# A change to a kernel

A Trainium2 kernel in Tile for eight cores. Each change is traced through the code before it is run; then its result is given, and at the end why.

## The inputs

From the reference program:

~~~python
kernel_name = 'mk_conv_preact_d2_conv_nchw256_d11418'
~~~

The reference program's inputs, by name, type and shape, before any split over the cores:

~~~text
x: bfloat16 [16, 256, 128, 128]
L0_conv_w1: bfloat16 [256, 256]
L0_conv_b1: bfloat16 [256]
L0_conv_w2: bfloat16 [256, 256]
L0_conv_b2: bfloat16 [256]
L1_conv_attn_w1: bfloat16 [64, 256]
L1_conv_attn_w2: bfloat16 [256, 64]
L1_conv_refine_w: bfloat16 [256, 1, 3, 3]
L1_conv_refine_b: bfloat16 [256]
~~~

## The kernel

This version passes the check below. Parts that the changes do not touch are left out, as marked.

~~~python
import numpy as np
import concourse.bass as bass
from concourse import mybir
from concourse.libnrt import get_dma_mask_from_physical, ArmIdentity
F32 = mybir.dt.float32
BF16 = mybir.dt.bfloat16
ACT = mybir.ActivationFunctionType
OP = mybir.AluOpType
ENG = mybir.EngineType
NB = 16
NLAND = 3
EPS = 1e-5
def input_shard_spec():
    return {}
def _arms(n=128):
    return {int(ArmIdentity(k, n=n).logical): ArmIdentity(k, n=n).pa for k in range(n)}
class Plan:
    HOP = 0.15
    def __init__(self, slots):
        self.tasks, self.slots = [], slots
    def add(self, name, eng, dur, fn, deps=(), prio=0, take=None, give=None):
        t = dict(name=name, eng=eng, dur=dur, fn=fn, prio=prio, take=take, give=give, n=len(self.tasks))
        t["deps"] = [d if isinstance(d, tuple) else (d, 0.0) for d in deps if d is not None]
        self.tasks.append(t)
        return t
    def order(self):
        free = {}
        slots = {k: [0.0] * n for k, n in self.slots.items()}
        users = {}
        for t in self.tasks:
            if t["give"] is not None:
                users[t["give"]["n"]] = users.get(t["give"]["n"], 0) + 1
        waiting = {t["n"]: len(t["deps"]) for t in self.tasks}
        after = {}
# ... lines 35 to 39 left out
        while ready:
# ... lines 41 to 56 left out
            t["start"], t["end"] = at, at + t["dur"]
            free[t["eng"]] = t["end"]
            if t["take"]:
                s = slots[t["take"]]
                s.remove(min(s))
            if t["give"] is not None:
                n = t["give"]["n"]
                users[n] -= 1
                last[n] = max(last.get(n, 0.0), t["end"])
                if not users[n]:
                    slots[t["give"]["take"]].append(last[n])
            out.append(t)
            for w in after.get(t["n"], ()):
# ... lines 70 to 72 left out
        assert len(out) == len(self.tasks), [t["name"] for t in self.tasks if "end" not in t][:8]
        out.sort(key=lambda t: (t["start"], t["n"]))
        return out
def kernel(tc, ins, outs):
    nc = tc.nc
    x, out = ins["x"], outs[0]
    xv = x.rearrange("b (h p) r w -> b p h r w", p=128)
    ov = out.rearrange(
        "b (h i c) (k j r) w -> b h j c k i (r w)", h=2, i=4, c=32, k=8, j=4, r=4
    )
    pid = nc.sync.partition_id()
    P = 128
    pidx = np.arange(P)
    table = np.concatenate(
        [
            (pidx[:, None] // 8 == pidx[None, :] // 8) / 8.0,
            (pidx[:, None] % 32 == pidx[None, :] % 32) / 64.0,
            (pidx[:, None] % 32 == pidx[None, :] % 32) * 1.0,
            (pidx[:, None] // 8 == pidx[None, :] // 8) / (8.0 * 16384),
            np.eye(P),
            (pidx[:, None] % 32 == np.arange(32)[None, :]) * 1.0,
            (pidx[:, None] // 32 == np.arange(4)[None, :]) * 1.0,
        ],
        axis=1,
# ... lines 97 to 111 left out
    ):
        nc.scalar.preload_act_table_set("natural_log_exp_and_others")
        kt = cp.tile([P, table.shape[1]], F32, name="kt")
        et = cp.tile([P, 4], F32, name="et")
        w1n = cp.tile([P, 2, 256], BF16, name="w1n")
        w2n = cp.tile([P, 2, 256], BF16, name="w2n")
        a1n = cp.tile([64, 256], BF16, name="a1n")
        a2n = cp.tile([P, 2, 64], BF16, name="a2n")
        bb = cp.tile([P, 2, 2], BF16, name="bb")
        rw = cp.tile([P, 2, 9], BF16, name="rw")
        xt = {}
        def load(b):
            t = xp.tile([P, 2, 18, 128], BF16, name="xt")
            xt[b] = t
            nc.sync.dma_start(out=t[:, :, 1:17, :], in_=xv[b, :, :, bass.ds(pid * 16, 16), :])
            nc.sync.dma_start(out=t[:, :, 0:1, :], in_=xv[b, :, :, bass.ds((pid * 16 + 127) % 128, 1), :])
            nc.sync.dma_start(out=t[:, :, 17:18, :], in_=xv[b, :, :, bass.ds((pid * 16 + 16) % 128, 1), :])
# ... lines 129 to 140 left out
        idb = cp.tile([P, P], BF16, name="idb")
        d32 = cp.tile([P, 32], BF16, name="d32")
        nc.vector.tensor_copy(idb[:], I128)
        nc.vector.tensor_copy(d32[:], D32)
        w1T = cp.tile([P, 2, 256], BF16, name="w1T")
        w2T = cp.tile([P, 2, 256], BF16, name="w2T")
        a1T = cp.tile([P, 2, 64], F32, name="a1T")
        a2T = cp.tile([64, 2, 128], F32, name="a2T")
        for wn, wT in ((w1n, w1T), (w2n, w2T)):
            for kh in range(2):
                ps = pp.tile([P, 512], F32, name="sm")
# ... lines 152 to 160 left out
        ps = pp.tile([P, 512], F32, name="sm")
        for kh in range(2):
            nc.tensor.matmul(ps[:, kh * 64 : kh * 64 + 64], lhsT=a1n[:, kh * 128 : kh * 128 + 128], rhs=idb[0:64, 0:64], start=True, stop=True)
        nc.vector.tensor_copy(a1T[:].rearrange("p a b -> p (a b)"), ps[:, 0:128])
        ps = pp.tile([P, 512], F32, name="sm")
        for oh in range(2):
            nc.tensor.matmul(ps[0:64, oh * 128 : oh * 128 + 128], lhsT=a2n[:, oh, :], rhs=idb[:], start=True, stop=True)
        nc.vector.tensor_copy(a2T[:].rearrange("p a b -> p (a b)"), ps[0:64, 0:256])
        wd = cp.tile([P, 2, 9, 32], BF16, name="wd")
        rwf = cp.tile([P, 2, 9], F32, name="rwf")
        nc.vector.tensor_copy(rwf[:], rw[:])
        for h in range(2):
            for t in range(9):
                nc.vector.tensor_scalar(wd[:, h, t, :], d32[:], rwf[:, h, t : t + 1], None, op0=OP.mult)
        bf = cp.tile([P, 2, 2], F32, name="bf")
        nc.vector.tensor_copy(bf[:], bb[:])
        zeros = cp.tile([P, 36], F32, name="zeros")
        nc.vector.memset(zeros[:], 0.0)
        FS = [6, 8, 8, 64]
        exch = [[cp.tile([P, 8, FS[s]], F32, name=f"ex{s}_{q}") for q in range(2)] for s in range(4)]
        own = [[cp.tile([P, FS[s]], F32, name=f"own{s}_{q}") for q in range(2)] for s in range(4)]
        for q in range(2):
            nc.vector.memset(own[0][q][:], 1.0)
        land = [cp.tile([P, 8, 4, 512], BF16, name=f"land{q}") for q in range(NLAND)]
        crx = [cp.tile([P, 8, 1], F32, name=f"crx{q}") for q in range(NLAND)]
        cro = [cp.tile([P, 1], F32, name=f"cro{q}") for q in range(NLAND)]
        outs_shared = [e[:] for s in exch for e in s] + [t[:] for t in land] + [t[:] for t in crx]
        order = tc.manual_schedule(engines={ENG.PE, ENG.DVE, ENG.Activation, ENG.Pool, ENG.SP})
        with (
            tc.collective(replica_groups=[list(range(8))], shared_outs=outs_shared, sems=8 + 2 * NLAND) as cc,
            order,
        ):
            landsem = cc.sems[8 : 8 + NLAND]
            credsem = cc.sems[8 + NLAND :]
            V, G_, A_ = nc.vector, nc.gpsimd, nc.scalar
            plan = Plan({"mm": 3, "sm": 2})
            EXCH, XY = 5.0, mybir.AxisListType.XY
            S = {}
            T = {}
            def exchange(s, b):
                q = b % 2
                sem = cc.sems[2 * s + q]
                inc = cc.remote_dma_broadcast_einops(
                    exch[s][q][:], own[s][q][:], remote_sem=sem, repeat="R p f -> S p R f"
                )
                cc.wait_inc(sem, inc, acquire=[exch[s][q][:]])
            def small(b, name, w):
                S[name, b] = sp.tile([P] + list(w), F32, name=name)
                return S[name, b]
            def rsqrt(dst, src):
                A_.activation(dst, src, ACT.Ln)
                A_.activation(dst, dst, ACT.Exp, scale=-0.5)
            def psum(pool, key):
                if pool == "mm":
                    S[key] = mp.tile([P, 2, 512], F32, name="mm")
                else:
                    S[key] = pp.tile([P, 512], F32, name="sm")
                return S[key]
            def task(key, eng, dur, fn, deps=(), lag=0.0, **kw):
                b = key[1]
                def go():
                    with nc.named_scope(f"{key[0][0].upper()}{b}"):
                        fn()
                deps = [d if isinstance(d[-1], float) else (d, 0.0) for d in deps if d is not None]
                deps = [(T[d], lat) for d, lat in deps if d[1] >= 0]
                if "give" in kw:
                    kw["give"] = T[kw["give"]]
                T[key] = plan.add(key, eng, dur, go, deps, prio=b + lag, **kw)
            def stage_a(b):
                t = xt
                for h in range(2):
                    for n in range(4):
                        def f(h=h, n=n):
                            if (h, n) == (0, 0):
                                S["st", b] = sp.tile([P, 2, 4, 6], F32, name="st0")
                            V.bn_stats(S["st", b][:, h, n, :], xt[b][:, h, 1 + 4 * n : 5 + 4 * n, :].rearrange("p r w -> p (r w)"))
                        task(("a_bn", b, h, n), "DVE", 0.6, f, [(("ld", b), 6.0)])
                    def f(h=h):
                        V.bn_aggr(own[0][b % 2][:, 3 * h + 1 : 3 * h + 3], S["st", b][:, h].rearrange("p a b -> p (a b)"))
                    task(("a_ag", b, h), "DVE", 0.1, f, [(("a_bn", b, h, 3), 0.15), ("c_1", b - 2)])
                task(("a_x", b), "Pool", 0.1, lambda: exchange(0, b), [("a_ag", b, 0), ("a_ag", b, 1)])
            def fold_tasks(b, st, wT, scale, mean, bias, first, sc_task, prev_conv):
                def f_ml():
                    ml = S["ml" + st, b] = sp.tile([P, 2, 2], BF16, name="ml" + st)
                    G_.tensor_copy(ml[:, :, 0], mean())
                    G_.tensor_tensor(ml[:, :, 1], mean(), ml[:, :, 0], op=OP.subtract)
                task((st + "_ml", b), "Pool", 0.3, f_ml, [first])
                def f_ws():
                    ws = S["ws" + st, b] = sp.tile([P, 2, 256], BF16, name="ws" + st, bufs=1)
                    for kh in range(2):
                        V.tensor_scalar(ws[:, kh, :], wT[:, kh, :], scale()[:, kh : kh + 1], None, op0=OP.mult)
                task((st + "_ws", b), "DVE", 0.3, f_ws, [sc_task] + prev_conv, lag=-0.5)
                def f_bp():
                    ps = psum("sm", ("bp" + st, b))
                    ws, ml = S["ws" + st, b], S["ml" + st, b]
                    for oh in range(2):
                        for kh in range(2):
                            nc.tensor.matmul(
                                ps[:, 2 * oh : 2 * oh + 2],
                                lhsT=ws[:, kh, oh * 128 : oh * 128 + 128],
                                rhs=ml[:, kh, :],
                                start=(kh == 0),
                                stop=(kh == 1),
                            )
                task((st + "_bp", b), "PE", 0.25, f_bp, [(st + "_ws", b), (st + "_ml", b)], lag=-0.5, take="sm")
                def f_bs():
                    bs = small(b, "bs" + st, [2])
                    pv = S["bp" + st, b][:, 0:4].rearrange("p (o l) -> p o l", l=2)
                    V.tensor_tensor(bs[:], bias, pv[:, :, 0], op=OP.subtract)
                    V.tensor_tensor(bs[:], bs[:], pv[:, :, 1], op=OP.subtract)
                task((st + "_bs", b), "DVE", 0.2, f_bs, [(st + "_bp", b)], lag=-0.5, give=(st + "_bp", b))
            def conv_unit(b, st, src, oh, u):
                def f():
                    ps = psum("mm", ("mm" + st, b, oh, u))
                    ws = S["ws" + st, b]
                    for kh in range(2):
                        for q in range(2):
                            r0 = 1 + 8 * u + 4 * q
                            nc.tensor.matmul(
                                ps[:, q, :],
                                lhsT=ws[:, kh, oh * 128 : oh * 128 + 128],
                                rhs=src()[:, kh, r0 : r0 + 4, :],
                                start=(kh == 0),
                                stop=(kh == 1),
                            )
                return f
            def conv_halo(b, st, src, oh):
                def f():
                    ps = psum("sm", ("sm" + st, b, oh))
                    ws = S["ws" + st, b]
                    for kh in range(2):
                        nc.tensor.matmul(
                            ps[:, 0:256],
                            lhsT=ws[:, kh, oh * 128 : oh * 128 + 128],
                            rhs=src()[:, kh, 0:18:17, :],
                            start=(kh == 0),
                            stop=(kh == 1),
                        )
                return f
            def stage_b(b):
                def f1():
                    mv = S["mv", b] = sp.tile([P, 2, 2], F32, name="mv0", bufs=4)
                    for h in range(2):
                        V.bn_aggr(mv[:, h, :], exch[0][b % 2][:, :, 3 * h : 3 * h + 3])
                    mean, var = mv[:, :, 0], mv[:, :, 1]
                    e4 = small(b, "e40", [4])
                    V.tensor_copy(e4[:, 0:2], mean)
                    V.tensor_tensor(e4[:, 2:4], mean, mean, op=OP.mult)
                    V.tensor_tensor(e4[:, 2:4], e4[:, 2:4], var, op=OP.add)
                task(("b_1", b), "DVE", 0.7, f1, [(("a_x", b), EXCH)], lag=-0.5)
                def f2():
                    ps = psum("sm", ("bg", b))
                    nc.tensor.matmul(ps[:, 0:4], lhsT=G, rhs=S["e40", b][:], start=True, stop=True)
                task(("b_2", b), "PE", 0.1, f2, [("b_1", b)], lag=-0.5, take="sm")
                def f3():
                    g4 = small(b, "g40", [4])
                    V.tensor_copy(g4[:], S["bg", b][:, 0:4])
                    sq = small(b, "sq0", [2])
                    V.tensor_tensor(sq[:], g4[:, 0:2], g4[:, 0:2], op=OP.mult)
                    V.tensor_tensor(sq[:], g4[:, 2:4], sq[:], op=OP.subtract)
                    sc = small(b, "sc0", [2])
                    V.tensor_scalar(sc[:], sq[:], EPS, EPS * EPS, op0=OP.mult, op1=OP.add)
                    V.tensor_tensor(sc[:], sc[:], S["mv", b][:, :, 1], op=OP.add)
                task(("b_3", b), "DVE", 0.7, f3, [("b_2", b)], lag=-0.5, give=("b_2", b))
                task(("b_4", b), "ACT", 0.4, lambda: rsqrt(S["sc0", b][:], S["sc0", b][:]), [("b_3", b)], lag=-0.5)
                fold_tasks(
                    b, "b", w1T, lambda: S["sc0", b], lambda: S["mv", b][:, :, 0], bf[:, 0, :], ("b_1", b), ("b_4", b),
                    [("b_pe", b - 1, 1, 1), ("b_hp", b - 1, 1)],
                )
                for oh in range(2):
                    for u in range(2):
                        free = [("c_pe", b - 1, 1, 1), ("c_hp", b - 1, 1)]
                        task(("b_pe", b, oh, u), "PE", 1.06, conv_unit(b, "b", lambda: xt[b], oh, u), [("b_bp", b)] + free, take="mm")
                        def f(oh=oh, u=u):
                            if (oh, u) == (0, 0):
                                S["ht", b] = wp.tile([P, 2, 18, 128], BF16, name="ht")
                            n = 2 * oh + u
                            A_.activation(
                                S["ht", b][:, oh, 1 + 8 * u : 9 + 8 * u, :].rearrange("p r w -> p (r w)"),
                                S["mmb", b, oh, u][:].rearrange("p a b -> p (a b)"),
                                ACT.Relu,
                                bias=S["bsb", b][:, oh : oh + 1],
                                accum_out=own[1][b % 2][:, n : n + 1],
                            )
                        task(("b_ev", b, oh, u), "ACT", 1.12, f, [("b_pe", b, oh, u), ("b_bs", b)] + free, give=("b_pe", b, oh, u))
                        def f(oh=oh, u=u):
                            n = 2 * oh + u
                            d = S["ht", b][:, oh, 1 + 8 * u : 9 + 8 * u, :].rearrange("p r w -> p (r w)")
                            jk = wp.tile([P, 1024], BF16, name="junk")
                            V.scalar_tensor_tensor(
                                jk[:], d, 1.0, d, op0=OP.mult, op1=OP.mult, accum_out=own[1][b % 2][:, 4 + n : 5 + n]
                            )
                        task(("b_sq", b, oh, u), "DVE", 1.15, f, [("b_ev", b, oh, u), ("d_1", b - 2)])
                    task(("b_hp", b, oh), "PE", 0.28, conv_halo(b, "b", lambda: xt[b], oh), [("b_bp", b), ("c_hp", b - 1, 1), ("b_pe", b, oh, 1)], lag=0.1, take="sm")
                    def f(oh=oh):
                        pv = S["smb", b, oh][:, 0:256].rearrange("p (r w) -> p r w", r=2)
                        A_.activation(S["ht", b][:, oh, 0:18:17, :], pv, ACT.Relu, bias=S["bsb", b][:, oh : oh + 1])
                    task(("b_he", b, oh), "ACT", 0.37, f, [("b_hp", b, oh), ("b_bs", b), ("b_ev", b, 0, 0)], lag=0.1, give=("b_hp", b, oh))
                task(("b_x", b), "Pool", 0.1, lambda: exchange(1, b), [("b_sq", b, oh, u) for oh in range(2) for u in range(2)])
            def gather_sums(s, b, name):
                rd = small(b, name, [2, 2])
                v = exch[s][b % 2][:].rearrange("p k (s o u) -> p (s o) k u", s=2, u=2)
                V.tensor_reduce(rd[:].rearrange("p a b -> p (a b)"), v, axis=XY, op=OP.add)
                return rd
            def stage_c(b):
                def f1():
                    rd = gather_sums(1, b, "rd1")
                    mv = small(b, "mv1", [2, 2])
                    V.tensor_scalar(mv[:], rd[:], 1.0 / 16384, None, op0=OP.mult)
                    sc = small(b, "sc1", [2])
                    V.tensor_tensor(sc[:], mv[:, 0, :], mv[:, 0, :], op=OP.mult)
                    V.tensor_tensor(sc[:], mv[:, 1, :], sc[:], op=OP.subtract)
                    V.tensor_scalar(sc[:], sc[:], 0.0, EPS, op0=OP.max, op1=OP.add)
                task(("c_1", b), "DVE", 0.7, f1, [(("b_x", b), EXCH)], lag=-0.5)
                task(("c_2", b), "ACT", 0.4, lambda: rsqrt(S["sc1", b][:], S["sc1", b][:]), [("c_1", b)], lag=-0.5)
                fold_tasks(
                    b, "c", w2T, lambda: S["sc1", b], lambda: S["mv1", b][:, 0, :], bf[:, 1, :], ("c_1", b), ("c_2", b),
                    [("c_pe", b - 1, 1, 1), ("c_hp", b - 1, 1)],
                )
                for oh in range(2):
                    for u in range(2):
                        free = [("f_pe", b - 2, 1, 1)]
                        need = [("c_bp", b), ("b_ev", b, 1, 1)] + free
                        task(("c_pe", b, oh, u), "PE", 1.06, conv_unit(b, "c", lambda: S["ht", b], oh, u), need, take="mm")
                        def f(oh=oh, u=u):
                            if (oh, u) == (0, 0):
                                S["x1", b] = wp.tile([P, 2, 18, 132], BF16, name="x1", bufs=2)
                            n = 2 * oh + u
                            A_.activation(
                                S["x1", b][:, oh, 1 + 8 * u : 9 + 8 * u, 2:130],
                                S["mmc", b, oh, u][:].rearrange("p a (r w) -> p (a r) w", w=128),
                                ACT.Relu,
                                bias=S["bsc", b][:, oh : oh + 1],
                                accum_out=own[2][b % 2][:, n : n + 1],
                            )
                        task(("c_ev", b, oh, u), "ACT", 1.12, f, [("c_pe", b, oh, u), ("c_bs", b)] + free, give=("c_pe", b, oh, u))
                        on_pool = oh == 0
                        def f(oh=oh, u=u, eng=G_ if on_pool else V):
                            r = slice(1 + 8 * u, 9 + 8 * u)
                            d = S["x1", b][:, oh, r, 2:130]
                            eng.tensor_tensor(d, d, xt[b][:, oh, r, :], op=OP.add)
                        task(("c_ad", b, oh, u), "Pool" if on_pool else "DVE", 2.0 if on_pool else 0.6, f, [("c_ev", b, oh, u)])
                        on_act = oh == 0
                        def f(oh=oh, u=u, on_act=on_act):
                            n = 2 * oh + u
                            d = S["x1", b][:, oh, 1 + 8 * u : 9 + 8 * u, 2:130]
                            o = own[2][b % 2][:, 4 + n : 5 + n]
                            jk = wp.tile([P, 1024], BF16, name="junka" if on_act else "junk")
                            jv = jk[:].rearrange("p (r w) -> p r w", w=128)
                            if on_act:
                                A_.activation(jv, d, ACT.Square, accum_out=o)
                            else:
                                V.scalar_tensor_tensor(jv, d, 1.0, d, op0=OP.mult, op1=OP.mult, accum_out=o)
                        task(("c_sq", b, oh, u), "ACT" if on_act else "DVE", 1.15, f, [("c_ad", b, oh, u)])
                    task(("c_hp", b, oh), "PE", 0.28, conv_halo(b, "c", lambda: S["ht", b], oh), [("c_bp", b), ("b_he", b, 1), ("c_pe", b, oh, 1)], lag=0.1, take="sm")
                    def f(oh=oh):
                        pv = S["smc", b, oh][:, 0:256].rearrange("p (r w) -> p r w", r=2)
                        A_.activation(S["x1", b][:, oh, 0:18:17, 2:130], pv, ACT.Relu, bias=S["bsc", b][:, oh : oh + 1])
                    task(("c_he", b, oh), "ACT", 0.37, f, [("c_hp", b, oh), ("c_bs", b), ("c_ev", b, 0, 0)], lag=0.1, give=("c_hp", b, oh))
                    def f(oh=oh):
                        d = S["x1", b][:, oh, 0:18:17, 2:130]
                        V.tensor_tensor(d, d, xt[b][:, oh, 0:18:17, :], op=OP.add)
                    task(("c_ha", b, oh), "DVE", 0.2, f, [("c_he", b, oh)], lag=0.1)
                task(("c_x", b), "Pool", 0.1, lambda: exchange(2, b), [("c_sq", b, oh, u) for oh in range(2) for u in range(2)])
            def stage_d(b):
                def f1():
                    rd = gather_sums(2, b, "rd2")
                    V.scalar_tensor_tensor(rd[:, 0, :], S["mv", b][:, :, 0], 16384.0, rd[:, 0, :], op0=OP.mult, op1=OP.add)
                task(("d_1", b), "DVE", 0.3, f1, [(("c_x", b), EXCH)], lag=-0.5)
                def f2():
                    ps = psum("sm", ("dg", b))
                    nc.tensor.matmul(ps[:, 0:4], lhsT=GN, rhs=S["rd2", b][:].rearrange("p a b -> p (a b)"), start=True, stop=True)
                task(("d_2", b), "PE", 0.1, f2, [("d_1", b)], lag=-0.5, take="sm")
                task(("d_3", b), "DVE", 0.1, lambda: V.tensor_copy(small(b, "g42", [4])[:], S["dg", b][:, 0:4]), [("d_2", b)], lag=-0.5, give=("d_2", b))
                def f4():
                    g4, t = S["g42", b], S["x1", b]
                    mo = small(b, "mo", [2, 2])
                    G_.tensor_copy(
                        t[:, :, :, 1:131:129],
                        g4[:, 0:2].rearrange("p (h a b) -> p h a b", a=1, b=1).broadcast_to([P, 2, 18, 2]),
                    )
                    for h in range(2):
                        G_.tensor_scalar(mo[:, h, :], et[:, 2:4], g4[:, h : h + 1], None, op0=OP.mult)
                def f5(h, e):
                    row = S["x1", b][:, h, 17 * e, 2:130]
                    G_.tensor_scalar(row, row, et[:, e : e + 1], S["mo", b][:, h, e : e + 1], op0=OP.mult, op1=OP.add)
# ... lines 447 to 449 left out
                def f6():
                    g4 = S["g42", b]
                    rs = small(b, "rs", [2])
                    V.tensor_tensor(rs[:], g4[:, 0:2], g4[:, 0:2], op=OP.mult)
                    V.tensor_tensor(rs[:], g4[:, 2:4], rs[:], op=OP.subtract)
                    V.tensor_scalar(rs[:], rs[:], 0.0, EPS, op0=OP.max, op1=OP.add)
                task(("d_6", b), "DVE", 0.4, f6, [("d_3", b)])
                task(("d_7", b), "ACT", 0.4, lambda: rsqrt(S["rs", b][:], S["rs", b][:]), [("d_6", b)])
                def f8():
                    pm = small(b, "pm", [2])
                    V.scalar_tensor_tensor(pm[:], S["rd2", b][:, 0, :], 1.0 / 16384, S["g42", b][:, 0:2], op0=OP.mult, op1=OP.subtract)
                    V.tensor_tensor(pm[:], pm[:], S["rs", b][:], op=OP.mult)
                task(("d_8", b), "DVE", 0.3, f8, [("d_7", b)])
                def f9():
                    ps = psum("sm", ("da", b))
                    for kh in range(2):
                        nc.tensor.matmul(ps[0:64, 0:1], lhsT=a1T[:, kh, :], rhs=S["pm", b][:, kh : kh + 1], start=(kh == 0), stop=(kh == 1))
                task(("d_9", b), "PE", 0.15, f9, [("d_8", b)], take="sm")
                def f10():
                    hid = S["hid", b] = sp.tile([64, 1], F32, name="hid")
                    V.tensor_copy(hid[:], S["da", b][0:64, 0:1])
                    V.scalar_tensor_tensor(hid[:], hid[:], 0.01, hid[:], op0=OP.mult, op1=OP.max)
                task(("d_10", b), "DVE", 0.3, f10, [("d_9", b)], give=("d_9", b))
                def f11():
                    ps = psum("sm", ("db", b))
                    for oh in range(2):
                        nc.tensor.matmul(ps[:, oh : oh + 1], lhsT=a2T[:, oh, :], rhs=S["hid", b][:], start=True, stop=True)
# ... lines 477 to 483 left out
                def f14():
                    ga = S["ga", b]
                    V.tensor_scalar(ga[:], ga[:], 1.0, None, op0=OP.add)
                    V.reciprocal(ga[:], ga[:])
                    V.tensor_tensor(ga[:], ga[:], S["rs", b][:], op=OP.mult)
                    g8 = small(b, "g8", [2, 4])
                    for h in range(2):
                        V.tensor_scalar(g8[:, h, :], K4, ga[:, h : h + 1], None, op0=OP.mult)
                task(("d_14", b), "DVE", 0.8, f14, [("d_13", b)])
                def f15():
                    ps = psum("sm", ("dm", b))
                    nc.tensor.matmul(ps[:, 0:8], lhsT=M, rhs=S["g8", b][:].rearrange("p a b -> p (a b)"), start=True, stop=True)
                task(("d_15", b), "PE", 0.1, f15, [("d_14", b)], take="sm")
                def f16():
                    gp = small(b, "gp", [2, 8])
                    V.tensor_copy(gp[:, 0, :], S["dm", b][:, 0:8])
                    V.tensor_tensor(gp[:, 1, :], gp[:, 0, :], gp[:, 0, :], op=OP.mult)
                task(("d_16", b), "DVE", 0.25, f16, [("d_15", b)], give=("d_15", b))
            TAPS = [1, 4, 7, 0, 3, 6, 2, 5, 8]
            def stage_e(b):
                ob = own[3][b % 2][:].rearrange("p (u f) -> p u f", f=8)
                for h in range(2):
                    for pr in range(2):
                        def f(h=h, pr=pr):
                            ps = psum("mm", ("mme", b, h, pr))
                            t = S["x1", b]
                            for n, tap in enumerate(TAPS):
                                dr, dc = tap // 3, tap % 3
                                for ii in range(2):
                                    i = 2 * pr + ii
                                    for j in range(4):
                                        nc.tensor.matmul(
                                            ps[32 * j : 32 * j + 32, ii, :].rearrange("p (r w) -> p r w", w=128),
                                            lhsT=wd[32 * i : 32 * i + 32, h, tap, :],
                                            rhs=t[32 * i : 32 * i + 32, h, 4 * j + dr : 4 * j + dr + 4, 1 + dc : 129 + dc],
                                            start=(n == 0),
                                            stop=(n == 8),
                                            skip_group_check=True,
                                        )
                        task(("e_pe", b, h, pr), "PE", 2.4, f, [("d_5", b, h), ("f_pe", b - 1, 1, 1)], take="mm")
                        free = []
                        u = 4 * h + 2 * pr
                        def f(h=h, pr=pr, u=u):
                            if u == 0:
                                S["ct", b] = wp.tile([P, 8, 512], BF16, name="ct")
                            A_.activation(S["ct", b][:, u : u + 2, :], S["mme", b, h, pr][:], ACT.Identity)
                        task(("e_ev", b, h, pr), "ACT", 1.0, f, [("e_pe", b, h, pr)] + free, give=("e_pe", b, h, pr))
                        def f(u=u):
                            for ii in range(2):
                                V.bn_stats(ob[:, u + ii, 0:6], S["ct", b][:, u + ii, :])
                        task(("e_bn", b, h, pr), "DVE", 1.25, f, [("e_ev", b, h, pr)])
                    def f(h=h):
                        raw = ob[:, 4 * h : 4 * h + 4, 0:6].rearrange("p u (e f) -> p u e f", f=3)
                        sq = small(b, f"sqc{h}", [4, 2])
                        V.tensor_tensor(sq[:], raw[:, :, :, 1], raw[:, :, :, 1], op=OP.mult)
                        V.scalar_tensor_tensor(
                            ob[:, 4 * h : 4 * h + 4, 6:8], raw[:, :, :, 2], 1.0 / 256, sq[:], op0=OP.mult, op1=OP.add
                        )
                    task(("e_q", b, h), "DVE", 0.3, f, [("e_bn", b, h, 0), ("e_bn", b, h, 1)])
                task(("e_x", b), "Pool", 0.1, lambda: exchange(3, b), [("e_q", b, 0), ("e_q", b, 1)])
            def stage_f(b):
                def f1():
                    ex = exch[3][b % 2][:].rearrange("p k (u f) -> p u k f", f=8)
                    ms = small(b, "ms", [2, 8])
                    raw = ex[:, :, :, 0:6].rearrange("p u k (e f) -> p u k e f", f=3)
                    V.tensor_reduce(ms[:, 0, :], raw[:, :, :, :, 1], axis=XY, op=OP.add)
                    V.tensor_reduce(ms[:, 1, :], ex[:, :, :, 6:8], axis=XY, op=OP.add)
                task(("f_1", b), "DVE", 0.45, f1, [(("e_x", b), EXCH)], lag=-0.5)
                def f2():
                    ps = psum("sm", ("fm", b))
                    nc.tensor.matmul(ps[:, 0:16], lhsT=M64, rhs=S["ms", b][:].rearrange("p a b -> p (a b)"), start=True, stop=True)
                task(("f_2", b), "PE", 0.1, f2, [("f_1", b)], lag=-0.5, take="sm")
                def f3():
                    me = small(b, "me", [2, 8])
                    V.tensor_copy(me[:].rearrange("p a b -> p (a b)"), S["fm", b][:, 0:16])
                    va = small(b, "va", [8])
                    gp = S["gp", b]
                    V.tensor_tensor(va[:], me[:, 0, :], me[:, 0, :], op=OP.mult)
                    V.tensor_tensor(va[:], me[:, 1, :], va[:], op=OP.subtract)
                    V.scalar_tensor_tensor(va[:], va[:], 0.0, gp[:, 1, :], op0=OP.max, op1=OP.mult)
                    V.tensor_scalar(va[:], va[:], EPS, None, op0=OP.add)
                task(("f_3", b), "DVE", 0.8, f3, [("f_2", b), ("d_16", b)], lag=-0.5, give=("f_2", b))
                task(("f_4", b), "ACT", 0.4, lambda: rsqrt(S["va", b][:], S["va", b][:]), [("f_3", b)], lag=-0.5)
                def f5():
                    sc = small(b, "scf", [8])
                    me = S["me", b]
                    V.tensor_tensor(sc[:], S["va", b][:], S["gp", b][:, 0, :], op=OP.mult)
                    s9 = small(b, "s9", [2, 8])
                    V.tensor_scalar(s9[:, 0, :], sc[:], 0.99, None, op0=OP.mult)
                    V.tensor_tensor(s9[:, 1, :], s9[:, 0, :], me[:, 0, :], op=OP.mult)
                    bi = small(b, "bif", [8])
                    V.scalar_tensor_tensor(bi[:], sc[:], -1.0, me[:, 0, :], op0=OP.mult, op1=OP.mult)
                task(("f_5", b), "DVE", 0.6, f5, [("f_4", b)], lag=-0.5)
                def f6(h):
                    if h == 0:
                        s1 = small(b, "s1", [8])
                        G_.tensor_scalar(s1[:], S["scf", b][:], 0.01, None, op0=OP.mult)
                        S["dgn", b] = sp.tile([P, 8, 128], BF16, name="dgn", bufs=1)
                    for u in range(4 * h, 4 * h + 4):
                        G_.tensor_scalar(S["dgn", b][:, u, :], idb[:], S["s1", b][:, u : u + 1], None, op0=OP.mult)
                for h in range(2):
                    task(("f_6", b, h), "Pool", 2.4, lambda h=h: f6(h), [("f_5", b), ("f_6", b, 0) if h else None, ("f_pe", b - 1, 1, 1)], lag=-0.4)
                for h in range(2):
                    s = (2 * b + h) % NLAND
                    U = 2 * b + h
                    def f(h=h):
                        o = S["mx", b, h] = wp.tile([P, 4, 512], BF16, name="mx", bufs=2)
                        s9 = S["s9", b]
                        for i in range(4):
                            u = 4 * h + i
                            V.tensor_scalar(
                                o[:, i, :], S["ct", b][:, u, :], s9[:, 0, u : u + 1], s9[:, 1, u : u + 1], op0=OP.mult, op1=OP.max
                            )
                    task(("f_mx", b, h), "DVE", 1.3, f, [("f_5", b), ("f_pe", b - 1, h, 1)], lag=-0.3)
                    for pr in range(2):
                        def f(h=h, pr=pr):
                            ps = psum("mm", ("mmf", b, h, pr))
                            t, c, o = S["x1", b], S["ct", b], S["mx", b, h]
                            for ii in range(2):
                                i = 2 * pr + ii
                                for j in range(4):
                                    nc.tensor.matmul(
                                        ps[32 * j : 32 * j + 32, ii, :].rearrange("p (r w) -> p r w", w=128),
                                        lhsT=d32[32 * i : 32 * i + 32, :],
                                        rhs=t[32 * i : 32 * i + 32, h, 4 * j + 1 : 4 * j + 5, 2:130],
                                        start=True,
                                        stop=False,
                                        skip_group_check=True,
                                    )
                            for lhs, rhs, stop in (("o", o, False), ("d", c, True)):
                                for ii in range(2):
                                    i = 2 * pr + ii
                                    u = 4 * h + i
                                    nc.tensor.matmul(
                                        ps[:, ii, :],
                                        lhsT=S["dgn", b][:, u, :] if stop else idb[:],
                                        rhs=c[:, u, :] if stop else o[:, i, :],
                                        start=False,
                                        stop=stop,
                                        skip_group_check=True,
                                    )
                        task(("f_pe", b, h, pr), "PE", 1.5, f, [("f_mx", b, h), ("f_6", b, h), ("store", *divmod(U - NLAND, 2))], take="mm")
                        def f(h=h, pr=pr, s=s):
                            for ii in range(2):
                                i = 2 * pr + ii
                                u = 4 * h + i
                                A_.activation(land[s][:, 0, i, :], S["mmf", b, h, pr][:, ii, :], ACT.Identity, bias=S["bif", b][:, u : u + 1])
                        task(("f_ev", b, h, pr), "ACT", 1.2, f, [("f_pe", b, h, pr), ("store", *divmod(U - NLAND, 2))], give=("f_pe", b, h, pr))
                    if U >= NLAND:
                        def f(s=s):
                            G_.tensor_copy(cro[s][:], land[s][:, 0, 3, 0:1])
                            S["inc", s] = cc.remote_dma_broadcast_einops(
                                crx[s][:], cro[s][:], remote_sem=credsem[s], repeat="R p f -> S p R f"
                            )
                        task(("f_cr", b, h), "Pool", 0.25, f, [("f_ev", b, h, 1)], lag=-0.5)
                    def f(h=h, s=s, U=U):
                        if U >= NLAND:
                            cc.wait_inc(credsem[s], S["inc", s], acquire=[crx[s][:]], block_collective=True)
                        deliver(b, h)
                    task(("f_dl", b, h), "Pool", 0.2, f, [(("f_cr", b, h), 4.0) if U >= NLAND else None, ("f_ev", b, h, 1)], lag=-0.5)
                    task(("store", b, h), "ST", 11.7, lambda: None, [(("f_dl", b, h), 8.0)])
            def deliver(b, h):
                s = (2 * b + h) % NLAND
                for arm in tc.SwitchCoreId(engines=[ENG.Pool, ENG.SP], n=128):
                    rank = arm.logical % 8
                    base = arm.logical - rank
                    root = phys[base]
                    if rank:
                        cc.remote_dma(
                            land[s][:, rank, :, :],
                            land[s][:, 0, :, :],
                            remote_sem=landsem[s],
                            pid=root.pnc,
                            routing_id=root.rid,
                            dma_engine_mask=get_dma_mask_from_physical(arm.pa.phys, root.phys),
                        )
                    else:
                        n = sum(
                            get_dma_mask_from_physical(phys[base + r].phys, root.phys).bit_count() for r in range(1, 8)
                        )
                        cc.wait_inc(landsem[s], n, acquire=[land[s][:]])
                        for j in range(4):
                            nc.sync.dma_start(out=ov[b, h, j], in_=land[s][32 * j : 32 * j + 32])
            for b in range(NB):
                if b:
                    task(("ld", b), "SP", 2.0, lambda b=b: load(b), [("c_ad", b - 3, 0, 1), ("c_ad", b - 3, 1, 1), ("c_ha", b - 3, 1)])
                else:
                    task(("ld", b), "SP", 0.1, lambda: None)
                stage_a(b)
                stage_b(b)
# ... lines 674 to 680 left out
~~~

## The check

Each version is built for the chip and then run in the instruction-level simulator with its race detector on. The run must end, and the outputs must be finite and agree with the reference within bounds. A version can fail by a data race, a semaphore race, a deadlock, NaN or inf, wrong values, a read of memory that it has not written, or a refusal by the build. The simulator fills memory that was never written with NaN and refuses most reads of bytes that still belong to an earlier tile. Tile gives a tile its slot at its first write; tiles of one tag take their slots in the order in which the code first writes them, while other ready work may be reordered; a deadlock over slots is found when the kernel is built.

## Change 1, to the kernel above

~~~diff
--- before.py
+++ after.py
@@ -8,7 +8,8 @@
 OP = mybir.AluOpType
 ENG = mybir.EngineType
 NB = 16
-NLAND = 3
+NLAND = 4
+NCR = 8
 EPS = 1e-5
 def input_shard_spec():
     return {}
@@ -78,7 +79,7 @@
     x, out = ins["x"], outs[0]
     xv = x.rearrange("b (h p) r w -> b p h r w", p=128)
     ov = out.rearrange(
-        "b (h i c) (k j r) w -> b h j c k i (r w)", h=2, i=4, c=32, k=8, j=4, r=4
+        "b (h a i c) (k j r) w -> b h a j c k i (r w)", h=2, a=2, i=2, c=32, k=8, j=4, r=4
     )
     pid = nc.sync.partition_id()
     P = 128
@@ -181,20 +182,20 @@
         own = [[cp.tile([P, FS[s]], F32, name=f"own{s}_{q}") for q in range(2)] for s in range(4)]
         for q in range(2):
             nc.vector.memset(own[0][q][:], 1.0)
-        land = [cp.tile([P, 8, 4, 512], BF16, name=f"land{q}") for q in range(NLAND)]
-        crx = [cp.tile([P, 8, 1], F32, name=f"crx{q}") for q in range(NLAND)]
-        cro = [cp.tile([P, 1], F32, name=f"cro{q}") for q in range(NLAND)]
+        land = [cp.tile([P, 8, 2, 512], BF16, name=f"land{q}") for q in range(NLAND)]
+        crx = [cp.tile([1, 8, 1], F32, name=f"crx{q}") for q in range(NCR)]
+        cro = [cp.tile([1, 1], F32, name=f"cro{q}") for q in range(NCR)]
         outs_shared = [e[:] for s in exch for e in s] + [t[:] for t in land] + [t[:] for t in crx]
         order = tc.manual_schedule(engines={ENG.PE, ENG.DVE, ENG.Activation, ENG.Pool, ENG.SP})
         with (
-            tc.collective(replica_groups=[list(range(8))], shared_outs=outs_shared, sems=8 + 2 * NLAND) as cc,
+            tc.collective(replica_groups=[list(range(8))], shared_outs=outs_shared, sems=8 + NLAND + NCR) as cc,
             order,
         ):
             landsem = cc.sems[8 : 8 + NLAND]
             credsem = cc.sems[8 + NLAND :]
             V, G_, A_ = nc.vector, nc.gpsimd, nc.scalar
             plan = Plan({"mm": 3, "sm": 2})
-            EXCH, XY = 5.0, mybir.AxisListType.XY
+            EXCH, XY = 7.0, mybir.AxisListType.XY
             S = {}
             T = {}
             def exchange(s, b):
@@ -329,11 +330,11 @@
                 )
                 for oh in range(2):
                     for u in range(2):
-                        free = [("c_pe", b - 1, 1, 1), ("c_hp", b - 1, 1)]
+                        free = [("c_pe", b - 2, 1, 1), ("c_hp", b - 2, 1)]
                         task(("b_pe", b, oh, u), "PE", 1.06, conv_unit(b, "b", lambda: xt[b], oh, u), [("b_bp", b)] + free, take="mm")
                         def f(oh=oh, u=u):
                             if (oh, u) == (0, 0):
-                                S["ht", b] = wp.tile([P, 2, 18, 128], BF16, name="ht")
+                                S["ht", b] = wp.tile([P, 2, 18, 128], BF16, name="ht", bufs=2)
                             n = 2 * oh + u
                             A_.activation(
                                 S["ht", b][:, oh, 1 + 8 * u : 9 + 8 * u, :].rearrange("p r w -> p (r w)"),
@@ -351,7 +352,7 @@
                                 jk[:], d, 1.0, d, op0=OP.mult, op1=OP.mult, accum_out=own[1][b % 2][:, 4 + n : 5 + n]
                             )
                         task(("b_sq", b, oh, u), "DVE", 1.15, f, [("b_ev", b, oh, u), ("d_1", b - 2)])
-                    task(("b_hp", b, oh), "PE", 0.28, conv_halo(b, "b", lambda: xt[b], oh), [("b_bp", b), ("c_hp", b - 1, 1), ("b_pe", b, oh, 1)], lag=0.1, take="sm")
+                    task(("b_hp", b, oh), "PE", 0.28, conv_halo(b, "b", lambda: xt[b], oh), [("b_bp", b), ("c_hp", b - 2, 1), ("b_pe", b, oh, 1)], lag=0.1, take="sm")
                     def f(oh=oh):
                         pv = S["smb", b, oh][:, 0:256].rearrange("p (r w) -> p r w", r=2)
                         A_.activation(S["ht", b][:, oh, 0:18:17, :], pv, ACT.Relu, bias=S["bsb", b][:, oh : oh + 1])
@@ -379,12 +380,12 @@
                 )
                 for oh in range(2):
                     for u in range(2):
-                        free = [("f_pe", b - 2, 1, 1)]
+                        free = [("f_pe", b - 3, 1, 1)]
                         need = [("c_bp", b), ("b_ev", b, 1, 1)] + free
                         task(("c_pe", b, oh, u), "PE", 1.06, conv_unit(b, "c", lambda: S["ht", b], oh, u), need, take="mm")
                         def f(oh=oh, u=u):
                             if (oh, u) == (0, 0):
-                                S["x1", b] = wp.tile([P, 2, 18, 132], BF16, name="x1", bufs=2)
+                                S["x1", b] = wp.tile([P, 2, 18, 132], BF16, name="x1", bufs=3)
                             n = 2 * oh + u
                             A_.activation(
                                 S["x1", b][:, oh, 1 + 8 * u : 9 + 8 * u, 2:130],
@@ -411,7 +412,7 @@
                                 A_.activation(jv, d, ACT.Square, accum_out=o)
                             else:
                                 V.scalar_tensor_tensor(jv, d, 1.0, d, op0=OP.mult, op1=OP.mult, accum_out=o)
-                        task(("c_sq", b, oh, u), "ACT" if on_act else "DVE", 1.15, f, [("c_ad", b, oh, u)])
+                        task(("c_sq", b, oh, u), "ACT" if on_act else "DVE", 1.15, f, [("c_ad", b, oh, u), ("f_1", b - 2) if oh else None])
                     task(("c_hp", b, oh), "PE", 0.28, conv_halo(b, "c", lambda: S["ht", b], oh), [("c_bp", b), ("b_he", b, 1), ("c_pe", b, oh, 1)], lag=0.1, take="sm")
                     def f(oh=oh):
                         pv = S["smc", b, oh][:, 0:256].rearrange("p (r w) -> p r w", r=2)
@@ -520,12 +521,12 @@
                                             stop=(n == 8),
                                             skip_group_check=True,
                                         )
-                        task(("e_pe", b, h, pr), "PE", 2.4, f, [("d_5", b, h), ("f_pe", b - 1, 1, 1)], take="mm")
+                        task(("e_pe", b, h, pr), "PE", 2.4, f, [("d_5", b, h), ("f_pe", b - 2, 1, 1)], take="mm")
                         free = []
                         u = 4 * h + 2 * pr
                         def f(h=h, pr=pr, u=u):
                             if u == 0:
-                                S["ct", b] = wp.tile([P, 8, 512], BF16, name="ct")
+                                S["ct", b] = wp.tile([P, 8, 512], BF16, name="ct", bufs=2)
                             A_.activation(S["ct", b][:, u : u + 2, :], S["mme", b, h, pr][:], ACT.Identity)
                         task(("e_ev", b, h, pr), "ACT", 1.0, f, [("e_pe", b, h, pr)] + free, give=("e_pe", b, h, pr))
                         def f(u=u):
@@ -584,66 +585,71 @@
                 for h in range(2):
                     task(("f_6", b, h), "Pool", 2.4, lambda h=h: f6(h), [("f_5", b), ("f_6", b, 0) if h else None, ("f_pe", b - 1, 1, 1)], lag=-0.4)
                 for h in range(2):
-                    s = (2 * b + h) % NLAND
-                    U = 2 * b + h
-                    def f(h=h):
-                        o = S["mx", b, h] = wp.tile([P, 4, 512], BF16, name="mx", bufs=2)
-                        s9 = S["s9", b]
-                        for i in range(4):
-                            u = 4 * h + i
-                            V.tensor_scalar(
-                                o[:, i, :], S["ct", b][:, u, :], s9[:, 0, u : u + 1], s9[:, 1, u : u + 1], op0=OP.mult, op1=OP.max
+                    for pr in range(2):
+                        f_unit(b, h, pr)
+            def f_unit(b, h, pr):
+                U = 4 * b + 2 * h + pr
+                s, k = U % NLAND, U % NCR
+                u0 = 4 * h + 2 * pr
+                prev = lambda k: ((U - k) // 4, (U - k) // 2 % 2, (U - k) % 2)
+                def f():
+                    o = S["mx", U] = wp.tile([P, 2, 512], BF16, name="mx", bufs=3)
+                    s9 = S["s9", b]
+                    for ii in range(2):
+                        u = u0 + ii
+                        V.tensor_scalar(
+                            o[:, ii, :], S["ct", b][:, u, :], s9[:, 0, u : u + 1], s9[:, 1, u : u + 1], op0=OP.mult, op1=OP.max
+                        )
+                task(("f_mx", b, h, pr), "DVE", 0.65, f, [("f_5", b), ("f_pe", *prev(3))], lag=-0.3)
+                def f():
+                    ps = psum("mm", ("mmf", b, h, pr))
+                    t, c, o = S["x1", b], S["ct", b], S["mx", U]
+                    for ii in range(2):
+                        i = 2 * pr + ii
+                        for j in range(4):
+                            nc.tensor.matmul(
+                                ps[32 * j : 32 * j + 32, ii, :].rearrange("p (r w) -> p r w", w=128),
+                                lhsT=d32[32 * i : 32 * i + 32, :],
+                                rhs=t[32 * i : 32 * i + 32, h, 4 * j + 1 : 4 * j + 5, 2:130],
+                                start=True,
+                                stop=False,
+                                skip_group_check=True,
                             )
-                    task(("f_mx", b, h), "DVE", 1.3, f, [("f_5", b), ("f_pe", b - 1, h, 1)], lag=-0.3)
-                    for pr in range(2):
-                        def f(h=h, pr=pr):
-                            ps = psum("mm", ("mmf", b, h, pr))
-                            t, c, o = S["x1", b], S["ct", b], S["mx", b, h]
-                            for ii in range(2):
-                                i = 2 * pr + ii
-                                for j in range(4):
-                                    nc.tensor.matmul(
-                                        ps[32 * j : 32 * j + 32, ii, :].rearrange("p (r w) -> p r w", w=128),
-                                        lhsT=d32[32 * i : 32 * i + 32, :],
-                                        rhs=t[32 * i : 32 * i + 32, h, 4 * j + 1 : 4 * j + 5, 2:130],
-                                        start=True,
-                                        stop=False,
-                                        skip_group_check=True,
-                                    )
-                            for lhs, rhs, stop in (("o", o, False), ("d", c, True)):
-                                for ii in range(2):
-                                    i = 2 * pr + ii
-                                    u = 4 * h + i
-                                    nc.tensor.matmul(
-                                        ps[:, ii, :],
-                                        lhsT=S["dgn", b][:, u, :] if stop else idb[:],
-                                        rhs=c[:, u, :] if stop else o[:, i, :],
-                                        start=False,
-                                        stop=stop,
-                                        skip_group_check=True,
-                                    )
-                        task(("f_pe", b, h, pr), "PE", 1.5, f, [("f_mx", b, h), ("f_6", b, h), ("store", *divmod(U - NLAND, 2))], take="mm")
-                        def f(h=h, pr=pr, s=s):
-                            for ii in range(2):
-                                i = 2 * pr + ii
-                                u = 4 * h + i
-                                A_.activation(land[s][:, 0, i, :], S["mmf", b, h, pr][:, ii, :], ACT.Identity, bias=S["bif", b][:, u : u + 1])
-                        task(("f_ev", b, h, pr), "ACT", 1.2, f, [("f_pe", b, h, pr), ("store", *divmod(U - NLAND, 2))], give=("f_pe", b, h, pr))
+                    for ii in range(2):
+                        nc.tensor.matmul(ps[:, ii, :], lhsT=idb[:], rhs=o[:, ii, :], start=False, stop=False, skip_group_check=True)
+                    for ii in range(2):
+                        u = u0 + ii
+                        nc.tensor.matmul(
+                            ps[:, ii, :], lhsT=S["dgn", b][:, u, :], rhs=c[:, u, :], start=False, stop=True, skip_group_check=True
+                        )
+                task(("f_pe", b, h, pr), "PE", 1.5, f, [("f_mx", b, h, pr), ("f_6", b, h), ("store", *prev(NLAND))], take="mm")
+                def f():
+                    for ii in range(2):
+                        A_.activation(
+                            land[s][:, 0, ii, :], S["mmf", b, h, pr][:, ii, :], ACT.Identity, bias=S["bif", b][:, u0 + ii : u0 + ii + 1]
+                        )
+                if U >= NLAND:
+                    def f_cr():
+                        G_.memset(land[s][:, 0, 0, 0:1], 1.0)
+                        G_.tensor_copy(cro[k][:], land[s][0:1, 0, 0, 0:1])
+                        S["inc", k] = cc.remote_dma_broadcast_einops(
+                            crx[k][:], cro[k][:], remote_sem=credsem[k], repeat="R p f -> S p R f"
+                        )
+                    task(("f_cr", b, h, pr), "Pool", 0.25, f_cr, [("store", *prev(NLAND))], lag=-0.5)
+                task(
+                    ("f_ev", b, h, pr), "ACT", 1.2, f, [("f_pe", b, h, pr), ("f_cr", b, h, pr) if U >= NLAND else None],
+                    give=("f_pe", b, h, pr),
+                )
+                def f():
                     if U >= NLAND:
-                        def f(s=s):
-                            G_.tensor_copy(cro[s][:], land[s][:, 0, 3, 0:1])
-                            S["inc", s] = cc.remote_dma_broadcast_einops(
-                                crx[s][:], cro[s][:], remote_sem=credsem[s], repeat="R p f -> S p R f"
-                            )
-                        task(("f_cr", b, h), "Pool", 0.25, f, [("f_ev", b, h, 1)], lag=-0.5)
-                    def f(h=h, s=s, U=U):
-                        if U >= NLAND:
-                            cc.wait_inc(credsem[s], S["inc", s], acquire=[crx[s][:]], block_collective=True)
-                        deliver(b, h)
-                    task(("f_dl", b, h), "Pool", 0.2, f, [(("f_cr", b, h), 4.0) if U >= NLAND else None, ("f_ev", b, h, 1)], lag=-0.5)
-                    task(("store", b, h), "ST", 11.7, lambda: None, [(("f_dl", b, h), 8.0)])
-            def deliver(b, h):
-                s = (2 * b + h) % NLAND
+                        cc.wait_inc(credsem[k], S["inc", k], acquire=[crx[k][:]], block_collective=True)
+                    deliver(b, h, pr, s)
+                task(
+                    ("f_dl", b, h, pr), "Pool", 0.2, f,
+                    [(("f_cr", b, h, pr), EXCH) if U >= NLAND else None, ("f_ev", b, h, pr)], lag=-0.5,
+                )
+                task(("store", b, h, pr), "ST", 5.85, lambda: None, [(("f_dl", b, h, pr), 6.0)])
+            def deliver(b, h, pr, s):
                 for arm in tc.SwitchCoreId(engines=[ENG.Pool, ENG.SP], n=128):
                     rank = arm.logical % 8
                     base = arm.logical - rank
@@ -663,7 +669,7 @@
                         )
                         cc.wait_inc(landsem[s], n, acquire=[land[s][:]])
                         for j in range(4):
-                            nc.sync.dma_start(out=ov[b, h, j], in_=land[s][32 * j : 32 * j + 32])
+                            nc.sync.dma_start(out=ov[b, h, pr, j], in_=land[s][32 * j : 32 * j + 32])
             for b in range(NB):
                 if b:
                     task(("ld", b), "SP", 2.0, lambda b=b: load(b), [("c_ad", b - 3, 0, 1), ("c_ad", b - 3, 1, 1), ("c_ha", b - 3, 1)])
~~~

### Trace

1. The diff in order.
 - `NLAND` goes from 3 to 4, and `NCR = 8` is new.
 - `ov` splits i=4 into a=2, i=2.
 - `land` becomes [128,8,2,512] BF16 ×4. `crx` becomes [1,8,1] ×8 and `cro` [1,1] ×8. Semaphores become 8+4+8 = 20.
 - `EXCH` goes to 7.0, a planning time.
 - `ht`: 2 buffers, gate c_pe/c_hp of b-2. `x1`: 3 buffers, gate f_pe(b-3). `ct`: 2 buffers, gate f_pe(b-2).
 - `c_sq` with oh=1 gains `("f_1", b - 2)`.
 - Stage f is cut into units U = 4b+2h+pr, with slot s=U%4, credit k=U%8 and `mx` at 3 half-size buffers.
 - The credit moves in front of `f_ev`. `deliver` takes pr and s.

2. Shapes. `ov[b, h, pr, j]` leaves c=32, k=8, i=2, rw=512, and `land[s][32*j:32*j+32]` is [32,8,2,512]. Channel = 128h + 64a + 32i + c, equal to the old 128h + 32(2a+i) + c. The bias column u0+ii equals the old u. These agree.

3. Space per partition. `land` goes from 3·8·4·512·2 = 98304 B to 4·8·2·512·2 = 65536 B, freeing 32768 B. At most, `ht` adds 9216, `x1` 9504 and `ct` 8192, while `mx` falls from 8192 to 6144. Net growth of 24864 B fits in what was freed. The 16 credit tiles are small.

4. Dependency keys. U=0: prev(3) gives b=-1, dropped by `if d[1] >= 0`. U=3: prev(3) = (0,0,0), defined. U=30 (b=7,h=1,pr=0): prev(4) = U 26 = (6,1,0) and prev(3) = U 27 = (6,1,1). U=63: prev(4) = (14,1,1). The lambda's own `k` does not disturb the outer k=U%8. Each `f` object is passed to `task` before the name is rebound, and `f_cr` has its own name. `T["f_1", b-2]` exists in stage c because the old code already looked up f_pe(b-2) there, and f_1 is made earlier in stage f.

5. Does a credit still mean that the root has emptied the slot? `G_.memset(land[s][:, 0, 0, 0:1], 1.0)` writes all 128 partitions of bytes that all four stores `in_=land[s][32 * j : 32 * j + 32]` read. Tile orders this write after each store, and a store completes as a whole, ranks 1–7 included. `tensor_copy(cro...)` reads the memset value, and the broadcast reads cro. So a credit follows the stores of U-4. On another rank the memset waits for its own `remote_dma` source read. The copied byte is freshly written, not stale.

6. Does the 1.0 survive into the output? `f_ev` depends on `f_cr`, is written later in the program, and overwrites all of `land[s][:, 0, ii, :]`. For U<4 there is no memset. Pool touches SBUF only; [1,1] to [1,1] with a BF16-to-F32 conversion suits it.

7. Can credit U+8 reach `credsem[k]` before a slow core has waited for credit U? Core A issues f_cr(U+8) after its f_dl(U+4), through the `store` dependency. That f_dl waited for credit U+4 from all. Core B sent U+4 only after its f_dl(U), which waited for credit U. With k=U%8 the reuse distance is two slot turns, so that chain closes it. U=4 uses k=4, U=8 uses k=0 and U=12 reuses k=4 after f_dl(8). Every credit is waited for once.

8. Landing semaphore: a sender of U+4 passes its wait for credit U+4 first. The root sent that one only after the stores of U, hence after `cc.wait_inc(landsem[s], n, ...)` for U. Increments of U and U+4 cannot mix.

9. Exchange 3 loses a gate: `e_pe` now depends on f_pe(b-2). Can A's e_x(b) overwrite `exch[3][b%2]` while B still runs f_1(b-2)? The old chain through f_pe(b-1) is gone. However, A's e_x(b) follows d_1(b), which needs c_x(b) from every core. B's c_x(b) reads own[2] columns written by `c_sq(b,1,*)`. That task is on DVE (`on_act = oh == 0`) and is planned after f_1(b-2), also DVE. The Trainium skill's PSUM page calls the VectorE queue strict FIFO. Thus B's reads precede its c_x(b). The added dependency supplies the missing edge.

10. Exchange 2 likewise: A's c_x(b) follows A's f_1(b-2), which received e_x(b-2) from all. B's e_x(b-2) follows d_5, planned on the d chain after d_1(b-2); part of that registration is left out. Exchanges 0 and 1 keep their gates on c_1(b-2) and d_1(b-2).

11. Buffers. `ht` b reuses b-2, gated by c_pe/c_hp(b-2,1). `x1` b reuses b-3 and `ct` b reuses b-2, both gated by f_pe(.,1,1). `mx` U reuses U-3, gated by f_pe(U-3). Apart from f_pe(b,1,1), which follows f_pe(b,0,0) through that gate, f_pe units of one batch are not mutually ordered by a dependency, but earlier units become ready earlier.

12. Small tiles, default count unseen. If it is two, `gp`(b) needs f_5(b-2) planned before d_16(b). Only f_1(b-2) is now forced before c_x(b); f_5 follows f_1 in about 2.5 µs at the highest priority, while d_16 lies past a 7 µs exchange. `bif`(b) needs f_ev(b-2): e_pe(b) follows f_pe(b-2,1,1), and f_5(b) comes after four 2.4 µs convolutions and an exchange. The margins are large.

13. Could Pool waiting in f_cr stop all cores? Its memset waits for stores emitted in f_dl(U-4), earlier in the one order that every core follows. f_dl(U) waits for f_cr(U) of all cores, earlier again. The SP load waits for c_ad and c_ha of b-3, planned before it. No wait points forward.

14. PSUM: "mm" 3×2 banks plus "sm" 2 banks remains 8. The f_pe sequence per bank is unchanged: four `start=True` matmuls on separate quadrants, then idb, then dgn.

15. A one-partition broadcast of 4 bytes is new. The DMA page gives k=1 for a [1,1] transfer, with completion still at the full count. The code waits on the returned `inc`, so no constant goes stale. Whether the helper accepts one partition, or 20 semaphores, is not visible in the printed lines.

16. Weighing: no certain fault appears. The riskiest new access is e_x(b) into `exch[3]`, closed by `("f_1", b - 2) if oh`; next is the early credit, closed by the memset over all partitions. Residual doubt rests on the one-partition broadcast and unseen pool counts. The forecast is that the version passes.

Verdict before the run: it passes the check (chance of passing: 75 in 100).

### Result

The version passed the check.

## Why change 1 passed

A near version failed with a data race:

~~~text
concourse.bass_interp.WorkerRaceCondition: Worker process crashed during simulation: 1 (exit code 1), 2 (exit code 1), 3 (exit code 1), 4 (exit code 1), 5 (exit code 1), 6 (exit code 1), 7 (exit code 1), 8 (exit code 1)
Worker 1 raised bass_rust.RaceCondition: Multi-core race on crx2_217: prior op issued by core 6, current op issued by core 6 (detected on core 0)
WRITE(crx2_217) without proper synchronization with prior op WRITE(crx2_217) that updates collective_14_88 to 2, but this WRITE only waited on collective_14_88 >= 0.
[cut]
~~~

From that version to this one:

~~~diff
--- before.py
+++ after.py
@@ -10,4 +10,5 @@
 NB = 16
 NLAND = 4
+NCR = 8
 EPS = 1e-5
 def input_shard_spec():
@@ -183,10 +184,10 @@
             nc.vector.memset(own[0][q][:], 1.0)
         land = [cp.tile([P, 8, 2, 512], BF16, name=f"land{q}") for q in range(NLAND)]
-        crx = [cp.tile([1, 8, 1], F32, name=f"crx{q}") for q in range(NLAND)]
-        cro = [cp.tile([1, 1], F32, name=f"cro{q}") for q in range(NLAND)]
+        crx = [cp.tile([1, 8, 1], F32, name=f"crx{q}") for q in range(NCR)]
+        cro = [cp.tile([1, 1], F32, name=f"cro{q}") for q in range(NCR)]
         outs_shared = [e[:] for s in exch for e in s] + [t[:] for t in land] + [t[:] for t in crx]
         order = tc.manual_schedule(engines={ENG.PE, ENG.DVE, ENG.Activation, ENG.Pool, ENG.SP})
         with (
-            tc.collective(replica_groups=[list(range(8))], shared_outs=outs_shared, sems=8 + 2 * NLAND) as cc,
+            tc.collective(replica_groups=[list(range(8))], shared_outs=outs_shared, sems=8 + NLAND + NCR) as cc,
             order,
         ):
@@ -589,5 +590,5 @@
             def f_unit(b, h, pr):
                 U = 4 * b + 2 * h + pr
-                s = U % NLAND
+                s, k = U % NLAND, U % NCR
                 u0 = 4 * h + 2 * pr
                 prev = lambda k: ((U - k) // 4, (U - k) // 2 % 2, (U - k) % 2)
@@ -631,7 +632,7 @@
                     def f_cr():
                         G_.memset(land[s][:, 0, 0, 0:1], 1.0)
-                        G_.tensor_copy(cro[s][:], land[s][0:1, 0, 0, 0:1])
-                        S["inc", s] = cc.remote_dma_broadcast_einops(
-                            crx[s][:], cro[s][:], remote_sem=credsem[s], repeat="R p f -> S p R f"
+                        G_.tensor_copy(cro[k][:], land[s][0:1, 0, 0, 0:1])
+                        S["inc", k] = cc.remote_dma_broadcast_einops(
+                            crx[k][:], cro[k][:], remote_sem=credsem[k], repeat="R p f -> S p R f"
                         )
                     task(("f_cr", b, h, pr), "Pool", 0.25, f_cr, [("store", *prev(NLAND))], lag=-0.5)
@@ -642,5 +643,5 @@
                 def f():
                     if U >= NLAND:
-                        cc.wait_inc(credsem[s], S["inc", s], acquire=[crx[s][:]], block_collective=True)
+                        cc.wait_inc(credsem[k], S["inc", k], acquire=[crx[k][:]], block_collective=True)
                     deliver(b, h, pr, s)
                 task(
~~~

The likeliest break is the credit's own broadcast: a push rewrites `crx` on every core, and nothing but an earlier wait tells the sender that its last push to that tile has been consumed. In the near version `crx` and `credsem` are indexed by s=U%4, so the broadcast for U rewrites the tile of U-4. The only gate on it is `("store", *prev(NLAND))`, and f_dl(U-4) holds the wait for that credit. On a non-root core nothing shows that a peer has already met its wait for U-4. The message says so: core 6 writes `crx2_217` again after its own earlier write "that updates collective_14_88 to 2", having "only waited on collective_14_88 >= 0".

Here `s, k = U % NLAND, U % NCR` makes the same tile return at U-8. Between the two pushes lies `cc.wait_inc(credsem[k], S["inc", k], acquire=[crx[k][:]], block_collective=True)` for U-4. As a Pool wait it holds this core's later sends until all eight credits of U-4 have come, and each peer sent that credit, as a later send, behind its own blocking wait for U-8. So the old push has been waited for everywhere before the new one.

On a chip. No chip run of this version is shown, and a pass in the simulator leaves that open.

The trace in hindsight. The forecast was right, and step 7 decided it: "the reuse distance is two slot turns" is the fact that the near version lacks. Its chain is stated as issue order ("issues f_cr(U+8) after its f_dl(U+4)"); the settled fact that `block_collective=True` holds later sends makes it an ordering.

Step 1 says that the `c_sq` edge is added, which is correct. Recounting steps 3 and 4 gives 32768 freed against 24864 grown, and prev(3) of U=30 as (6,1,1); both stand. 

The result settles the doubts of step 12 (small-tile counts) and step 15 (one partition, 20 semaphores) for the build and the simulator only. Steps 10, 12 and 15 rested partly on unprinted lines.

To carry over. When a credit or flag is itself pushed into peers' memory, check that its tile and semaphore come back only after a wait that proves every peer consumed the earlier push; a ring as short as the data slots may lack that proof.
